# A change to a kernel

A Trainium2 kernel in Tile for eight cores. Each change is traced through the code before it is run; then its result is given, and at the end why.

## The inputs

From the reference program:

~~~python
kernel_name = 'mk_macaron_d1_jaxref_r8_c641a3'
~~~

The reference program's inputs, by name, type and shape, before any split over the cores:

~~~text
L0_attn_x: bfloat16 [4, 1024, 128]
L0_attn_gamma: bfloat16 [128]
L0_attn_w_q: bfloat16 [128, 1024]
L0_attn_w_kv: bfloat16 [128, 2048]
L0_attn_null_kv: bfloat16 [16, 4, 64]
L0_attn_q_scale: bfloat16 [64]
L0_attn_k_scale: bfloat16 [64]
L0_attn_w_out: bfloat16 [1024, 128]
L0_ffn_Wc: bfloat16 [128, 32, 4]
L0_ffn_bc: bfloat16 [32, 4]
L0_ffn_W1: bfloat16 [32, 4, 128, 32]
L0_ffn_b1: bfloat16 [32, 4, 32]
L0_ffn_W2: bfloat16 [32, 4, 128, 32]
L0_ffn_b2: bfloat16 [32, 4, 128]
~~~

## The kernel

This version passes the check below. Lines that stand in the diff are not repeated here, as marked.

~~~python
# ... lines 1 to 4 stand in the diff
from concourse.libnrt import PhysicalAddress
from concourse.kernels.custom_comms.operand import DstId, remote_transfer
from concourse.kernels.custom_comms.subchip_allgather import NODE, plan
from concourse.masks import make_identity
A = mybir.AluOpType
F = mybir.ActivationFunctionType
# ... lines 11 to 20 stand in the diff
        "L0_attn_x": (("core_a", "core_b"), "hbm", None),
        "L0_ffn_W1": (("core_a", "core_b", "hbm"), None, None, None),
        "L0_ffn_W2": (("core_a", "core_b", "hbm"), None, None, None),
# ... lines 24 to 63 stand in the diff
        for arm in tc.SwitchCoreId([mybir.EngineType.Pool], n=NODE):
            me = plan(2, arm.node_id_4 & 1)[arm.pa.phys]
            tr = []
            for par, w in enumerate(me.writes):
                pa = PhysicalAddress.from_phys(w.dst)
                src, dst = sends(me.rank, par)
                tr.append(
                    remote_transfer(
                        dst_ids=[DstId(rid=pa.rid, pnc=pa.pnc)],
                        dma_engine_mask=w.engines,
                        remote_sem=sem.sem,
                        src=src,
                        dst=dst,
                    )
                )
            cc.remote_dma_fused(tr)
# ... lines 80 to 147 stand in the diff
            n2 = cc.remote_dma_broadcast_einops(w2[:], w2t[:], remote_sem=s2, repeat="R p f -> S p R f")
            cc.wait_inc(s1, n1, acquire=[w1[:]])
            cc.wait_inc(s2, n2, acquire=[w2[:]])
        w1f = w1[:].rearrange("p r f -> p (r f)")
# ... lines 152 to 166 stand in the diff
            nc.sync.dma_start(
# ... lines 168 to 240 stand in the diff
            for t in range(4):
                nc.vector.bn_stats(st[:, t, :], x[:, t, :])
                nc.vector.bn_aggr(mv[:, t, :], st[:, t, :])
            r = wrk.tile([128, 4], FP, name=name + "r")
            if twice:
                nc.scalar.activation(r[:], mv[:, :, 1], F.Ln, scale=1.0 + EPS, bias=epst[:, 1:2])
            else:
                nc.scalar.activation(r[:], mv[:, :, 1], F.Ln, bias=epst[:, 0:1])
            nc.scalar.activation(r[:], r[:], F.Exp, scale=-0.5)
            xh = wrk.tile([128, 4, 128], BF, name=name + "xh")
            for t in range(4):
                nc.vector.tensor_scalar(
                    xh[:, t, :], x[:, t, :], mv[:, t, 0:1], r[:, t : t + 1], op0=A.subtract, op1=A.mult
                )
            return xh
        def transpose4(src, bank):
            for t in range(4):
                nc.tensor.transpose(bank[:, t, :], src[:, t, :], ident[:])
        def ffn(x, out, name):
            xh = layernorm(x, name, False)
            pt = bankA([128, 4, 128], BF)
            transpose4(xh, pt)
            xT = wrk.tile([128, 512], BF, name=name + "xT")
            nc.scalar.copy(xT[:], pt[:].rearrange("p t c -> p (t c)"))
            pl = bankA([128, 512])
            nc.tensor.matmul(pl[:], lhsT=wc[:], rhs=xT[:], start=True, stop=True)
            lt = wrk.tile([128, 16, 32], FP, name=name + "lt")
            nc.vector.scalar_tensor_tensor(
                lt[:],
                pl[:].rearrange("p (n t) -> p n t", t=32),
                bcf[:, 0:1],
                tie[:].unsqueeze(1).broadcast_to((128, 16, 32)),
                op0=A.add,
                op1=A.add,
            )
            mx = wrk.tile([128, 16], FP, name=name + "mx")
            nc.vector.tensor_reduce(mx[:], lt[:], axis=AX.X, op=A.max)
            pmT = wrk.tile([128, 4, 128], BF, name=name + "pmT")
            nc.vector.tensor_tensor(
                pmT[:].rearrange("p a (g t) -> p (a g) t", t=32),
                lt[:],
                mx[:].unsqueeze(2).broadcast_to((128, 16, 32)),
                op=A.is_equal,
            )
            pp = bankA([128, 4, 128], BF)
            transpose4(pmT, pp)
            pm = wrk.tile([128, 4, 128], BF, name=name + "pm")
            nc.scalar.copy(pm[:], pp[:])
            pt2 = wrk.tile([128, 128, 16], BF, name=name + "pt2")
            for g in range(4):
                bk = (bankO if g % 2 == 0 else bankP)([128, 4, 128])
                for t in range(4):
                    nc.tensor.matmul(
                        bk[:, t, :],
                        lhsT=xh[32 * g : 32 * g + 32, t, :],
                        rhs=pm[32 * g : 32 * g + 32, t, :],
                        start=True,
                        stop=True,
                        tile_position=(32 * g, 0),
                    )
                eng = nc.vector.tensor_copy if g % 2 == 0 else nc.scalar.copy
                eng(pt2[:, :, 4 * g : 4 * g + 4].rearrange("d e t -> d t e"), bk[:])
            rps = wrk.tile([128, 16, 128], BF, name=name + "rps")
            for q in range(4):
                bk = bankA([128, 8, 4, 16])
                nc.tensor.matmul(
                    bk[:].rearrange("p e s n -> p (e s n)"),
                    lhsT=b1[:],
                    rhs=onehot[:, q * 512 : (q + 1) * 512],
                    start=True,
                    stop=False,
                    skip_group_check=True,
                )
                for e in range(8):
                    ee = 8 * q + e
                    nc.tensor.matmul(
                        bk[:, e].rearrange("p s n -> p (s n)"),
                        lhsT=w1f[:, ee * 128 : (ee + 1) * 128],
                        rhs=pt2[:, 4 * ee : 4 * ee + 4, :].rearrange("p s n -> p (s n)"),
                        start=False,
                        stop=(e == 7),
                        skip_group_check=True,
                    )
                for s in range(4):
                    o = hb[32 * s : 32 * s + 32, 8 * q : 8 * q + 8, s, :]
                    i = bk[32 * s : 32 * s + 32, :, s, :]
                    if s % 2 == 0:
                        nc.vector.tensor_scalar_max(o, i, 0.0)
                    else:
                        nc.scalar.activation(o, i, F.Relu)
                b2k = (bankO if q % 2 == 0 else bankP)([128, 8, 4, 16])
                for e in range(8):
                    ee = 8 * q + e
                    nc.tensor.matmul(
                        b2k[:, e].rearrange("p s n -> p (s n)"),
                        lhsT=w2f[:, ee * 128 : (ee + 1) * 128],
                        rhs=hb[:, ee].rearrange("p s n -> p (s n)"),
                        start=True,
                        stop=True,
                    )
                eng = nc.vector.tensor_copy if q % 2 == 0 else nc.scalar.copy
                eng(
                    rps[:, :, 32 * q : 32 * q + 32].rearrange("d n e -> d e n"),
                    b2k[:].rearrange("p e s n -> p (e s) n"),
                )
            rts = wrk.tile([128, 16, 128], BF, name=name + "rts")
            for h in range(4):
                bk = bankA([128, 4, 128], BF)
                for j in range(4):
                    nc.tensor.transpose(bk[:, j, :], rps[:, 4 * h + j, :], ident[:])
                eng = nc.vector.tensor_copy if h % 2 == 0 else nc.scalar.copy
                eng(rts[:, 4 * h : 4 * h + 4, :], bk[:])
            res = bankP([128, 4, 128])
            for t in range(4):
                nc.tensor.matmul(
                    res[:, t, :], lhsT=pmT[:, t, :], rhs=b2[:], start=(t == 0), stop=False, skip_group_check=True
                )
            for g in range(4):
                for t in range(4):
                    nc.tensor.matmul(
                        res[32 * g : 32 * g + 32, t, :],
                        lhsT=pmT[:, t, 32 * g : 32 * g + 32],
                        rhs=rts[:, 4 * g + t, :],
                        start=False,
                        stop=True,
                        tile_position=(0, 32 * g),
                        skip_group_check=True,
# ... lines 368 to 537 stand in the diff
            nc,
            "x2",
            rec[:],
            lambda me, dst: (part[:, dst].rearrange("p t d -> p (t d)"), rec[:, me].rearrange("p t d -> p (t d)")),
        )
        x2 = wrk.tile([128, 4, 128], FP, name="x2")
# ... lines 544 to 550 stand in the diff
            n = cc.remote_dma_broadcast_einops(
                every[:], x3[:].rearrange("p t d -> p (t d)"), remote_sem=so, repeat="R p f -> S p R f"
            )
            cc.wait_inc(so, n, acquire=[every[:]])
        for b in range(4):
            for h in range(2):
                eng = nc.sync if h == 0 else nc.scalar
                eng.dma_start(
                    out=outs[0][b, h * 512 : (h + 1) * 512].rearrange("(t p) d -> p t d", p=128),
                    in_=every[:, 2 * b + h].rearrange("p (t d) -> p t d", d=128),
                )
~~~

## The check

Each version is built for the chip and then run in the instruction-level simulator with its race detector on. The run must end, and the outputs must be finite and agree with the reference within bounds. A version can fail by a data race, a semaphore race, a deadlock, NaN or inf, wrong values, a read of memory that it has not written, or a refusal by the build. The simulator fills memory that was never written with NaN and refuses most reads of bytes that still belong to an earlier tile. Tile gives a tile its slot at its first write; tiles of one tag take their slots in the order in which the code first writes them, while other ready work may be reordered; a deadlock over slots is found when the kernel is built. The race detector takes semaphore waits and drains, with what follows from them, as order. Queue order serves between TensorE's matmuls and transposes, except in the row-tile case below; on another engine it does not order a compute instruction's write after an earlier compute instruction's read, whatever the distance. It also counts as data races, when nothing orders them, two engines on one PSUM bank and 32-partition quadrant, reads included; two matmuls from different row tiles of one tiling mode into one bank and quadrant; and two Pool instructions in which different Q7 cores both read or both write the same 16 partitions, the cores being counted from each operand's start partition. A wait on an engine's compute instruction covers its earlier compute instructions. Most reads of SBUF or PSUM bytes last written under another tensor's name are refused, padding included.

## Change 1, to the kernel above

~~~diff
--- before.py
+++ after.py
@@ -1,4 +1,5 @@
 import math
+import ml_dtypes
 import numpy as np
 import concourse.bass as bass
 from concourse import mybir
@@ -11,10 +12,12 @@
 AX = mybir.AxisListType
 BF = mybir.dt.bfloat16
 FP = mybir.dt.float32
+NPBF = ml_dtypes.bfloat16
 HEADS, DH, N, D = 16, 64, 1024, 128
 SLOTS, PAIRS = 8, 4
-WID = [64, 128, 256, 512, 512, 512, 512, 512]
+KR = DH + 6
 EPS = 1e-5
+NEG = -30000.0
 GROUPS = [list(range(8))]
 def input_shard_spec():
     return {
@@ -24,40 +27,40 @@
     }
 def _slopes():
     start = 2.0 ** (-(2.0 ** (-(math.log2(HEADS) - 3.0))))
-    return np.array([start * start**i for i in range(HEADS)], dtype=np.float32)
-def _bias_cols():
-    cols, n = {}, 0
-    for s in range(SLOTS):
-        w = WID[s]
-        for c in range(N // w):
-            centre = c * w + w // 2
-            for u in range(8):
-                if 128 * u < (c + 1) * w:
-                    key = (s, centre - 128 * u)
-                    if key not in cols:
-                        cols[key] = n
-                        n += 1
-    return cols, n
+    return np.array([start * start**i for i in range(HEADS)], dtype=np.float32).astype(np.float64)
+def _split3(v):
+    hi = v.astype(NPBF)
+    r = v - hi.astype(np.float64)
+    mid = r.astype(NPBF)
+    lo = (r - mid.astype(np.float64)).astype(NPBF)
+    return np.stack([hi, mid, lo], axis=-1)
+AUG = PAIRS * 8 * 2 * 2 * 6
+C_MASK, C_M16, C_SEL, C_NUL, C_END = AUG, AUG + 128, AUG + 144, AUG + 272, AUG + 278
 def _tables():
     sl = _slopes()
-    cols, n = _bias_cols()
+    tab = np.zeros((2, 128, C_END), NPBF)
     p = np.arange(128)
-    bias = np.zeros((2, 128, n), np.float32)
-    for (s, delta), c in cols.items():
-        for h in range(2):
-            bias[h, :, c] = sl[2 * s + h] * (p - delta)
-    i = np.arange(N)
-    nul = np.zeros((2, 4, PAIRS, N), np.float32)
     for h in range(2):
-        for pr in range(PAIRS):
-            for hl in range(2):
-                s = 2 * pr + hl
-                w = WID[s]
-                q0 = (i // w) * w + w // 2
-                for k in range(2):
-                    nul[h, hl * 2 + k, pr] = sl[2 * s + h] * (k - 2 - q0) / 8.0
+        aug = np.ones((128, PAIRS, 8, 2, 2, 6), NPBF)
+        for s in range(SLOTS):
+            for u in range(8):
+                pos = _split3(sl[2 * s + h] * (128.0 * u + p))
+                aug[:, s // 2, u, 0, s % 2, 3:6] = pos
+                aug[:, s // 2, u, 1, s % 2, 0:3] = -pos
+        tab[h, :, :AUG] = aug.reshape(128, AUG)
+        tab[h, :, C_MASK:C_M16] = np.where(p[:, None] > p[None, :], NEG, 0.0).astype(NPBF)
+        row = np.arange(128)
+        tab[h, :, C_M16:C_SEL] = ((row[:, None] // 2) % 16 == np.arange(16)[None]).astype(NPBF)
+        for k in range(2):
+            for s in range(SLOTS):
+                r = k * 8 + s
+                tab[h, r, C_SEL:C_NUL] = ((row // 32 == s // 2) & (row // 16 % 2 == s % 2) & (row % 2 == k)).astype(NPBF)
+                tab[h, r, C_NUL : C_NUL + 3] = 1.0
+                tab[h, r, C_NUL + 3 : C_END] = _split3(np.array(sl[2 * s + h] * (k - 2.0)))
     tie = np.tile((np.arange(32, dtype=np.float32) * np.float32(1e-6 / 31.0))[None], (128, 1))
-    return bias, nul, tie, cols
+    oh = np.zeros((32, 32, 64), NPBF)
+    oh[np.arange(32), np.arange(32)] = 1.0
+    return tab, tie, oh.reshape(32, 2048)
 def _pair_exchange(tc, nc, name, out, sends):
     with tc.collective(replica_groups=GROUPS, shared_outs=[out], sems=1, stream=name) as cc:
         (sem,) = cc.sems
@@ -80,68 +83,57 @@
         cc.wait_inc(sem, 16, acquire=[out])
 def kernel(tc, ins, outs):
     nc = tc.nc
-    bias_np, nul_np, tie_np, bcols = _tables()
-    nbias = bias_np.shape[2]
-    bias_dr = nc.inline_tensor(bias_np, name="bias_tab")
-    nul_dr = nc.inline_tensor(nul_np, name="nul_tab")
+    tab_np, tie_np, oh_np = _tables()
+    tab_dr = nc.inline_tensor(tab_np, name="const_tab")
     tie_dr = nc.inline_tensor(tie_np, name="tie_tab")
-    oh = np.zeros((32, 32, 64), np.float32)
-    oh[np.arange(32), np.arange(32)] = 1.0
-    oh_dr = nc.inline_tensor(oh.reshape(32, 2048), name="oh_tab")
-    m4 = np.zeros((4, 2), np.float32)
-    m4[0:2, 0] = 1.0
-    m4[2:4, 1] = 1.0
-    m4_dr = nc.inline_tensor(m4, name="m4_tab")
+    oh_dr = nc.inline_tensor(oh_np, name="oh_tab")
     pid = nc.partition_id()
     half = pid % 2
     with (
         tc.sbuf_pool(name="cst", bufs=1) as cst,
         tc.sbuf_pool(name="wrk", bufs=1) as wrk,
         tc.sbuf_pool(name="rot", bufs=2) as rot,
-        tc.psum_pool(name="ps", bufs=1) as ps,
     ):
-        def bankA(shape, dt=FP):
-            return ps.tile(shape, dt, tag="A", name="bA", bufs=4)
-        def bankO(shape, dt=FP):
-            return ps.tile(shape, dt, tag="O", name="bO", bufs=2)
-        def bankP(shape, dt=FP):
-            return ps.tile(shape, dt, tag="P", name="bP", bufs=2)
-        def banksB(k, shape, dt=FP):
-            return [(bankO if i % 2 == 0 else bankP)(shape, dt) for i in range(k)]
         x0 = cst.tile([128, 4, 128], BF, name="x0")
+        w1l = cst.tile([128, 512], BF, name="w1l")
+        w2l = cst.tile([128, 512], BF, name="w2l")
         nc.sync.dma_start(out=x0[:], in_=ins["L0_attn_x"][0].rearrange("(t p) d -> p t d", p=128))
-        w1l = cst.tile([128, 512], BF, name="w1l")
         nc.scalar.dma_start(
+            out=w2l[:].rearrange("p (e f) -> p e f", f=32), in_=ins["L0_ffn_W2"].rearrange("e s d f -> d (e s) f")
+        )
+        nc.sync.dma_start(
             out=w1l[:].rearrange("p (e f) -> p e f", f=32), in_=ins["L0_ffn_W1"].rearrange("e s d f -> d (e s) f")
         )
-        w2l = cst.tile([128, 512], BF, name="w2l")
-        nc.sync.dma_start(
-            out=w2l[:].rearrange("p (e f) -> p e f", f=32), in_=ins["L0_ffn_W2"].rearrange("e s d f -> d (e s) f")
-        )
+        nc.scalar.preload_act_table_set("natural_log_exp_and_others")
+        ident = cst.tile([128, 128], BF, name="ident")
+        make_identity(nc, ident[:])
         wc = cst.tile([128, 128], BF, name="wc")
-        nc.scalar.dma_start(out=wc[:], in_=ins["L0_ffn_Wc"].rearrange("d e s -> d (e s)"))
+        nc.sync.dma_start(out=wc[:], in_=ins["L0_ffn_Wc"].rearrange("d e s -> d (e s)"))
         bcb = cst.tile([128, 1], BF, name="bcb")
         nc.sync.dma_start(out=bcb[:], in_=ins["L0_ffn_bc"].rearrange("e (s o) -> (e s) o", o=1))
         tie = cst.tile([128, 32], FP, name="tie")
-        nc.scalar.dma_start(out=tie[:], in_=tie_dr[:])
+        nc.sync.dma_start(out=tie[:], in_=tie_dr[:])
         b1 = cst.tile([32, 128], BF, name="b1")
         nc.sync.dma_start(out=b1[:], in_=ins["L0_ffn_b1"].rearrange("e s f -> e (s f)"))
         onehot = cst.tile([32, 2048], BF, name="onehot")
-        nc.gpsimd.dma_start(out=onehot[:], in_=oh_dr[:])
+        nc.sync.dma_start(out=onehot[:], in_=oh_dr[:])
         b2 = cst.tile([128, 128], BF, name="b2")
-        nc.scalar.dma_start(out=b2[:], in_=ins["L0_ffn_b2"].rearrange("e s d -> (e s) d"))
-        ident = cst.tile([128, 128], BF, name="ident")
-        make_identity(nc, ident[:])
-        nc.scalar.preload_act_table_set("natural_log_exp_and_others")
+        nc.sync.dma_start(out=b2[:], in_=ins["L0_ffn_b2"].rearrange("e s d -> (e s) d"))
+        epst = cst.tile([128, 2], FP, name="epst")
+        nc.vector.memset(epst[:, 0:1], EPS)
+        nc.vector.memset(epst[:, 1:2], EPS * EPS)
         hb = cst.tile([128, 32, 4, 16], BF, name="hb")
-        nc.gpsimd.memset(hb[:], 0.0)
+        nc.vector.memset(hb[:], 0.0)
+        KA = cst.tile([128, SLOTS, N], BF, name="KA")
+        QA = cst.tile([128, SLOTS, N], BF, name="QA")
         w1 = cst.tile([128, 8, 512], BF, name="w1")
         w2 = cst.tile([128, 8, 512], BF, name="w2")
         w2t = cst.tile([128, 512], BF, name="w2t")
-        pw = bankP([128, 4, 128], BF)
-        for e in range(4):
-            nc.tensor.transpose(pw[:, e, :], w2l[:, e * 128 : (e + 1) * 128], ident[:])
-        nc.vector.tensor_copy(w2t[:], pw[:].rearrange("p e d -> p (e d)"))
+        with tc.psum_pool(name="psw", bufs=1) as psw:
+            pw = psw.tile([128, 4, 128], BF, name="pw")
+            for e in range(4):
+                nc.tensor.transpose(pw[:, e, :], w2l[:, e * 128 : (e + 1) * 128], ident[:])
+            nc.scalar.copy(w2t[:], pw[:].rearrange("p e d -> p (e d)"))
         with tc.collective(replica_groups=GROUPS, shared_outs=[w1[:], w2[:]], sems=2, stream="w") as cc:
             s1, s2 = cc.sems
             n1 = cc.remote_dma_broadcast_einops(w1[:], w1l[:], remote_sem=s1, repeat="R p f -> S p R f")
@@ -152,15 +144,28 @@
         w2f = w2[:].rearrange("p r f -> p (r f)")
         def head_cols(ap2):
             return ap2.rearrange("c (s t d) -> c s t d", t=2, d=DH)[:, :, bass.ds(half, 1), :].rearrange("c s o d -> c s (o d)")
-        wq = cst.tile([128, 512], BF, name="wq")
-        wk = cst.tile([128, 512], BF, name="wk")
+        wkq = cst.tile([128, 2, 512], BF, name="wkq")
         wv = cst.tile([128, 512], BF, name="wv")
         for t, src in (
-            (wq, ins["L0_attn_w_q"][:, :]),
-            (wk, ins["L0_attn_w_kv"][:, 0:1024]),
-            (wv, ins["L0_attn_w_kv"][:, 1024:2048]),
+            (wkq[:, 0], ins["L0_attn_w_kv"][:, 0:1024]),
+            (wkq[:, 1], ins["L0_attn_w_q"][:, :]),
+            (wv[:], ins["L0_attn_w_kv"][:, 1024:2048]),
         ):
-            nc.sync.dma_start(out=t[:].rearrange("c (s d) -> c s d", d=DH), in_=head_cols(src))
+            nc.sync.dma_start(out=t.rearrange("c (s d) -> c s d", d=DH), in_=head_cols(src))
+        gam = cst.tile([128, 1], BF, name="gam")
+        nc.sync.dma_start(out=gam[:], in_=ins["L0_attn_gamma"].rearrange("(d o) -> d o", o=1))
+        tab = cst.tile([128, C_END], BF, name="tab")
+        nc.sync.dma_start(out=tab[:], in_=tab_dr[bass.ds(half, 1)].rearrange("o p c -> (o p) c"))
+        qs = cst.tile([64, 2], BF, name="qs")
+        nc.sync.dma_start(out=qs[:, 0:1], in_=ins["L0_attn_q_scale"].rearrange("(d o) -> d o", o=1))
+        nc.sync.dma_start(out=qs[:, 1:2], in_=ins["L0_attn_k_scale"].rearrange("(d o) -> d o", o=1))
+        nkv = cst.tile([16, 2, DH], BF, name="nkv")
+        nv = ins["L0_attn_null_kv"].rearrange("(s t) (k c) d -> k t s (c d)", t=2, c=2)
+        for k in range(2):
+            nc.sync.dma_start(
+                out=nkv[8 * k : 8 * k + 8].rearrange("s c d -> s (c d)"),
+                in_=nv[k, bass.ds(half, 1)].rearrange("o s f -> (o s) f"),
+            )
         wo = cst.tile([128, PAIRS, 128], BF, name="wo")
         wov = ins["L0_attn_w_out"].rearrange("(p l t d) m -> l t d p m", l=2, t=2, d=DH)
         for l in range(2):
@@ -168,73 +173,62 @@
                 out=wo[64 * l : 64 * l + 64],
                 in_=wov[l, bass.ds(half, 1)].rearrange("o d p m -> (o d) p m"),
             )
-        gam = cst.tile([128, 1], BF, name="gam")
-        nc.sync.dma_start(out=gam[:], in_=ins["L0_attn_gamma"].rearrange("(d o) -> d o", o=1))
-        qs = cst.tile([128, 2], BF, name="qs")
-        for l in range(2):
-            nc.sync.dma_start(out=qs[64 * l : 64 * l + 64, 0:1], in_=ins["L0_attn_q_scale"].rearrange("(d o) -> d o", o=1))
-            nc.sync.dma_start(out=qs[64 * l : 64 * l + 64, 1:2], in_=ins["L0_attn_k_scale"].rearrange("(d o) -> d o", o=1))
-        bias = cst.tile([128, nbias], FP, name="bias")
-        nc.sync.dma_start(out=bias[:], in_=bias_dr[bass.ds(half, 1)].rearrange("o p c -> (o p) c"))
-        nulf = cst.tile([4, PAIRS, N], FP, name="nulf")
-        nc.sync.dma_start(out=nulf[:], in_=nul_dr[bass.ds(half, 1)].rearrange("o r p c -> (o r) p c"))
-        m4t = cst.tile([4, 2], FP, name="m4t")
-        nc.sync.dma_start(out=m4t[:], in_=m4_dr[:])
-        nkv = cst.tile([4, 2, PAIRS, DH], BF, name="nkv")
-        nv = ins["L0_attn_null_kv"].rearrange("(p l t) (n k) d -> l t n k p d", l=2, t=2, k=2)
-        for l in range(2):
-            for k in range(2):
-                nc.sync.dma_start(
-                    out=nkv[2 * l : 2 * l + 2, k],
-                    in_=nv[l, bass.ds(half, 1), :, k].rearrange("o n p d -> (o n) p d"),
-                )
+        def consts():
+            nc.gpsimd.memset(KA[64:128], 0.0)
+            nc.gpsimd.memset(QA[64:128], 0.0)
+            nc.gpsimd.memset(NK[:], 0.0)
+            nc.gpsimd.memset(pn[:], 0.0)
+            nc.gpsimd.tensor_copy(
+                KQB[:, :, :, DH:KR], tab[:, 0:AUG].rearrange("p (a b) -> p a b", b=6).rearrange("p (q a) b -> p q a b", q=PAIRS)
+            )
+            nc.gpsimd.memset(vaug[:, :, :, DH : DH + 1], 1.0)
+            nc.gpsimd.memset(c8[:], 1.0)
+            qsf = cst.tile([64, 2], FP, name="qsf")
+            nc.gpsimd.tensor_copy(qsf[:], qs[:])
+            nc.gpsimd.tensor_tensor(c8[0:64], qsf[:, 0:1], qsf[:, 1:2], op=A.mult)
+            nc.gpsimd.tensor_scalar(c8[0:64], c8[0:64], 8.0, None, op0=A.mult)
+            nsq = cst.tile([16, DH], FP, name="nsq")
+            nc.gpsimd.tensor_tensor(nsq[:], nkv[:, 0], nkv[:, 0], op=A.mult)
+            nss = cst.tile([16, 1], FP, name="nss")
+            nc.vector.tensor_reduce(nss[:], nsq[:], axis=AX.X, op=A.add)
+            nc.vector.tensor_scalar_max(nss[:], nss[:], 1e-24)
+            nc.scalar.activation(nss[:], nss[:], F.Ln)
+            nc.scalar.activation(nss[:], nss[:], F.Exp, scale=-0.5)
+            ntok = cst.tile([16, KR], BF, name="ntok")
+            nc.vector.tensor_scalar(ntok[:, 0:DH], nkv[:, 0], nss[:, 0:1], None, op0=A.mult)
+            nc.vector.tensor_copy(ntok[:, DH:KR], tab[0:16, C_NUL:C_END])
+            nvb = cst.tile([16, DH + 1], BF, name="nvb")
+            nc.gpsimd.memset(nvb[:], 1.0)
+            nc.gpsimd.tensor_copy(nvb[:, 0:DH], nkv[:, 1])
+            bk = bankP([128, 16], BF)
+            nc.tensor.transpose(bk[0:KR, :], ntok[:], ident[0:16, 0:16])
+            nc.vector.tensor_copy(NK[0:KR, :], bk[0:KR, :])
+            bk = bankP([128, DH + 1])
+            nc.tensor.matmul(bk[:], lhsT=tab[0:16, C_SEL:C_NUL], rhs=nvb[:], start=True, stop=True)
+            vb = cst.tile([128, DH + 1], BF, name="vb")
+            nc.vector.tensor_copy(vb[:], bk[:])
+            nc.gpsimd.tensor_tensor(
+                VN[:].rearrange("r l t d -> r (l t) d"),
+                vb[:].unsqueeze(1).broadcast_to((128, 16, DH + 1)),
+                tab[:, C_M16:C_SEL].unsqueeze(2).broadcast_to((128, 16, DH + 1)),
+                op=A.mult,
+            )
+        KQB = cst.tile([128, PAIRS, 32, KR], BF, name="KQB")
+        vaug = cst.tile([128, 8, SLOTS, DH + 1], BF, name="vaug")
+        NK = cst.tile([128, 16], BF, name="NK")
+        VN = cst.tile([128, 2, 8, DH + 1], BF, name="VN")
+        pn = cst.tile([128, PAIRS, 128], BF, name="pn")
+        PNT = cst.tile([128, PAIRS, 128], BF, name="PNT")
+        c8 = cst.tile([128, 1], FP, name="c8")
+        gamf = cst.tile([128, 1], FP, name="gamf")
         bcf = cst.tile([128, 1], FP, name="bcf")
-        nc.gpsimd.tensor_copy(bcf[:], bcb[:])
-        gamf = cst.tile([128, 1], FP, name="gamf")
-        nc.gpsimd.tensor_copy(gamf[:], gam[:])
-        qsf = cst.tile([128, 2], FP, name="qsf")
-        nc.gpsimd.tensor_copy(qsf[:], qs[:])
-        cc_ = cst.tile([128, 1], FP, name="cc_")
-        nc.gpsimd.tensor_tensor(cc_[:], qsf[:, 0:1], qsf[:, 1:2], op=A.mult)
-        c2 = cst.tile([128, 1], FP, name="c2")
-        nc.gpsimd.tensor_tensor(c2[:], cc_[:], cc_[:], op=A.mult)
-        ind = cst.tile([128, 4], BF, name="ind")
-        nc.gpsimd.memset(ind[:], 0.0)
-        nc.gpsimd.memset(ind[0:64, 0:1], 1.0)
-        nc.gpsimd.memset(ind[64:128, 1:2], 1.0)
-        nc.gpsimd.tensor_copy(ind[0:64, 2:3], c2[0:64])
-        nc.gpsimd.tensor_copy(ind[64:128, 3:4], c2[64:128])
-        epst = cst.tile([128, 3], FP, name="epst")
-        nc.gpsimd.memset(epst[:, 0:1], EPS)
-        nc.gpsimd.memset(epst[:, 1:2], EPS * EPS)
-        nc.gpsimd.memset(epst[:, 2:3], math.log(8.0))
-        nulh = cst.tile([4, PAIRS, N], BF, name="nulh")
-        nc.gpsimd.tensor_copy(nulh[:], nulf[:])
-        null = cst.tile([4, PAIRS, N], BF, name="null")
-        nc.gpsimd.tensor_tensor(nulf[:], nulf[:], nulh[:], op=A.subtract)
-        nc.gpsimd.tensor_copy(null[:], nulf[:])
-        nksq = cst.tile([4, PAIRS, DH], FP, name="nksq")
-        nc.gpsimd.tensor_tensor(nksq[:], nkv[:, 0], nkv[:, 0], op=A.mult)
-        nkss = cst.tile([4, PAIRS], FP, name="nkss")
-        nc.vector.tensor_reduce(nkss[:], nksq[:], axis=AX.X, op=A.add)
-        nc.vector.tensor_scalar_max(nkss[:], nkss[:], 1e-24)
-        nc.scalar.activation(nkss[:], nkss[:], F.Ln)
-        nc.scalar.activation(nkss[:], nkss[:], F.Exp, scale=-0.5)
-        nkn = cst.tile([4, PAIRS, DH], FP, name="nkn")
-        nc.gpsimd.tensor_tensor(nkn[:], nkv[:, 0], nkss[:].unsqueeze(2).broadcast_to((4, PAIRS, DH)), op=A.mult)
-        nkb = cst.tile([4, PAIRS, 2, DH], BF, name="nkb")
-        vnb = cst.tile([4, PAIRS, 2, DH + 1], BF, name="vnb")
-        for l in range(2):
-            nc.gpsimd.tensor_scalar(nkb[:, :, l], nkn[:], m4t[:, l : l + 1], None, op0=A.mult)
-            nc.gpsimd.tensor_scalar(vnb[:, :, l, 0:DH], nkv[:, 1], m4t[:, l : l + 1], None, op0=A.mult)
-            nc.gpsimd.tensor_copy(vnb[:, :, l, DH], m4t[:, l : l + 1].broadcast_to((4, PAIRS)))
-        nkT = cst.tile([128, PAIRS, 4], BF, name="nkT")
-        pn = bankP([128, PAIRS, 4], BF)
-        for p in range(PAIRS):
-            nc.tensor.transpose(pn[:, p, :], nkb[:, p].rearrange("r l d -> r (l d)"), ident[0:4, 0:4])
-        nc.vector.tensor_copy(nkT[:], pn[:])
-        vaug = cst.tile([128, 8, SLOTS, DH + 1], BF, name="vaug")
-        nc.gpsimd.memset(vaug[:, :, :, DH : DH + 1], 1.0)
+        nc.vector.tensor_copy(bcf[:], bcb[:])
+        def ffn_banks(ps):
+            return [
+                lambda shape, dt=FP, tag=tag, n=n: ps.tile(shape, dt, tag=tag, name="b" + tag, bufs=n)
+                for tag, n in (("A", 4), ("O", 2), ("P", 2))
+            ]
+        bankA = bankO = bankP = None
         def layernorm(x, name, twice):
             st = wrk.tile([128, 4, nc.vector.BN_STATS_DIM], FP, name=name + "st")
             mv = wrk.tile([128, 4, 2], FP, name=name + "mv")
@@ -368,170 +362,231 @@
                     )
             nc.vector.scalar_tensor_tensor(out[:], res[:], 0.5, x[:], op0=A.mult, op1=A.add)
         x1 = wrk.tile([128, 4, 128], FP, name="x1")
-        ffn(x0, x1, "f1")
-        xn = layernorm(x1, "at", True)
-        pt = bankA([128, 4, 128], BF)
-        transpose4(xn, pt)
-        xTo = wrk.tile([128, 512], BF, name="xTo")
-        nc.vector.tensor_scalar(xTo[:], pt[:].rearrange("p t c -> p (t c)"), gamf[:, 0:1], None, op0=A.mult)
-        XT = wrk.tile([128, 2, 512], BF, name="XT")
-        _pair_exchange(tc, nc, "x1", XT[:], lambda me, dst: (xTo[:], XT[:, me, :]))
-        XTf = XT[:].rearrange("p h c -> p (h c)")
-        KT = wrk.tile([128, PAIRS, N], BF, name="KT")
-        QT = wrk.tile([128, PAIRS, N], BF, name="QT")
-        QR = wrk.tile([128, PAIRS, N], BF, name="QR")
+        with tc.psum_pool(name="psf1", bufs=1) as ps:
+            bankA, bankO, bankP = ffn_banks(ps)
+            ffn(x0, x1, "f1")
+            consts()
+            nc.vector.tensor_copy(gamf[:], gam[:])
+            xn = layernorm(x1, "at", True)
+            pt = bankA([128, 4, 128], BF)
+            transpose4(xn, pt)
+            xTo = wrk.tile([128, 512], BF, name="xTo")
+            nc.vector.tensor_scalar(xTo[:], pt[:].rearrange("p t c -> p (t c)"), gamf[:, 0:1], None, op0=A.mult)
+            XT = wrk.tile([128, 2, 512], BF, name="XT")
+            _pair_exchange(tc, nc, "x1", XT[:], lambda me, dst: (xTo[:], XT[:, me, :]))
+            XTf = XT[:].rearrange("p h c -> p (h c)")
         OT = wrk.tile([128, PAIRS, N], BF, name="OT")
-        rk = wrk.tile([128, PAIRS, 8, 2], FP, name="rk")
-        def prep_v(u):
-            bk = bankP([128, 512])
-            nc.tensor.matmul(bk[:], lhsT=XTf[:, u * 128 : (u + 1) * 128], rhs=wv[:], start=True, stop=True)
-            nc.vector.tensor_copy(vaug[:, u, :, 0:DH], bk[:].rearrange("p (s d) -> p s d", d=DH))
-        def prep_pair(p):
-            sl = slice(p * 128, (p + 1) * 128)
-            sq = rot.tile([128, N], BF, name="sq")
-            sk = rot.tile([128, N], BF, name="sk")
-            for h in range(2):
-                c = slice(h * 512, h * 512 + 512)
-                bk = bankP([128, 512])
-                nc.tensor.matmul(bk[:], lhsT=wk[:, sl], rhs=XTf[:, c], start=True, stop=True)
-                nc.vector.tensor_copy(KT[:, p, c], bk[:])
-                bk = bankP([128, 512])
-                nc.tensor.matmul(bk[:], lhsT=wq[:, sl], rhs=XTf[:, c], start=True, stop=True)
-                nc.vector.tensor_copy(QR[:, p, c], bk[:])
-                nc.gpsimd.tensor_tensor(sk[:, c], KT[:, p, c], KT[:, p, c], op=A.mult)
-                nc.gpsimd.tensor_tensor(sq[:, c], QR[:, p, c], QR[:, p, c], op=A.mult)
-            ss = bankP([128, 8, 4])
-            sskp = bankP([128, 8, 2])
-            for u in range(8):
-                uc = slice(u * 128, (u + 1) * 128)
-                nc.tensor.matmul(sskp[:, u, :], lhsT=sk[:, uc], rhs=ind[:, 0:2], start=True, stop=True)
-                nc.tensor.matmul(ss[:, u, :], lhsT=sq[:, uc], rhs=ind[:], start=True, stop=True)
-            nn = rot.tile([128, 2, 8, 2], FP, name="nn")
-            nc.vector.tensor_scalar_max(nn[:, 0], sskp[:], 1e-24)
-            nc.vector.tensor_scalar_max(nn[:, 1], ss[:, :, 0:2], 1e-24)
-            nc.scalar.activation(nn[:], nn[:], F.Ln)
-            nc.scalar.activation(rk[:, p], nn[:, 0], F.Exp, scale=-0.5, bias=epst[:, 2:3])
-            rq = rot.tile([128, 8, 2], FP, name="rq")
-            nc.scalar.activation(rq[:], nn[:, 1], F.Exp, scale=-0.5)
-            rqh = rot.tile([128, 2, 8, 2], BF, name="rqh")
-            nc.gpsimd.tensor_copy(rqh[:, 0], rq[:])
-            nc.gpsimd.tensor_tensor(rqh[:, 1], rq[:], rqh[:, 0], op=A.subtract)
-            rqb = rot.tile([128, 2, 8, 2, DH], BF, name="rqb")
-            nc.gpsimd.tensor_copy(
-                rqb[:].rearrange("p a u l d -> p (a u l) d"),
-                rqh[:].rearrange("p a u l -> p (a u l)").unsqueeze(2).broadcast_to((128, 32, DH)),
-            )
-            for h in range(2):
-                bk = bankP([128, 512])
-                for t in range(4):
-                    for a in range(2):
+        rl = wrk.tile([128, PAIRS, 2, 2, 4], FP, name="rl")
+        part = wrk.tile([128, 2, 4, 128], BF, name="part")
+        with tc.psum_pool(name="psa", bufs=1) as ps:
+            def bankS():
+                return ps.tile([128, 2, 512], FP, tag="S", name="bS", bufs=2)
+            def bankO(shape, dt=FP):
+                return ps.tile(shape, dt, tag="O", name="bO", bufs=2)
+            def bankP(shape, dt=FP):
+                return ps.tile(shape, dt, tag="P", name="bP", bufs=2)
+            def prep_v(u):
+                bk = bankO([128, 512]) if u < 4 else bankP([128, 512])
+                nc.tensor.matmul(bk[:], lhsT=XTf[:, u * 128 : (u + 1) * 128], rhs=wv[:], start=True, stop=True)
+                eng = nc.scalar.copy if u < 4 else nc.vector.tensor_copy
+                eng(vaug[:, u, :, 0:DH], bk[:].rearrange("p (s d) -> p s d", d=DH))
+            def prep_a(p, uu, early=False):
+                bk = bankP([128, 8, DH])
+                for i in range(2):
+                    u = 2 * uu + i
+                    nc.tensor.matmul(
+                        bk[:, 4 * i : 4 * i + 4, :].rearrange("p a d -> p (a d)"),
+                        lhsT=XTf[:, u * 128 : (u + 1) * 128],
+                        rhs=wkq[:, :, p * 128 : (p + 1) * 128],
+                        start=True,
+                        stop=True,
+                    )
+                sq = rot.tile([128, 8, DH], FP, name="sq")
+                nc.scalar.activation(sq[:], bk[:], F.Square)
+                ss = rot.tile([128, 8], FP, name="ss")
+                nc.vector.tensor_reduce(ss[:], sq[:], axis=AX.X, op=A.add)
+                nc.vector.tensor_scalar_max(ss[:], ss[:], 1e-24)
+                rr = rot.tile([128, 8], FP, name="rr")
+                nc.scalar.activation(rr[:], ss[:], F.Ln)
+                nc.scalar.activation(rr[:], rr[:], F.Exp, scale=-0.5)
+                nc.vector.tensor_tensor(
+                    KQB[:, p, 8 * uu : 8 * uu + 8, 0:DH], bk[:], rr[:].unsqueeze(2).broadcast_to((128, 8, DH)), op=A.mult
+                )
+            def prep_b(p, uu, early=False):
+                bk = bankP([128, 2, 2, 2, 128], BF)
+                for kq in range(2):
+                    for l in range(2):
+                        for i in range(2):
+                            nc.tensor.transpose(
+                                bk[0:KR, kq, l, i, :], KQB[:, p, 8 * uu + 4 * i + 2 * kq + l, :], ident[:]
+                            )
+                c = slice(uu * 256, uu * 256 + 256)
+                nc.vector.tensor_copy(
+                    KA[0:KR, 2 * p : 2 * p + 2, c], bk[0:KR, 0].rearrange("r l i c -> r l (i c)")
+                )
+                nc.vector.tensor_scalar(
+                    QA[0:KR, 2 * p : 2 * p + 2, c],
+                    bk[0:KR, 1].rearrange("r l i c -> r l (i c)"),
+                    c8[0:KR, 0:1],
+                    None,
+                    op0=A.mult,
+                )
+            def null_keys(p, qb):
+                bk = bankP([128, 2, 4, 2])
+                for l in range(2):
+                    s = 2 * p + l
+                    for t in range(4):
+                        c = qb * 512 + t * 128
                         nc.tensor.matmul(
-                            bk[:, t * 128 : (t + 1) * 128],
-                            lhsT=rqb[:, a, 4 * h + t].rearrange("p l d -> p (l d)"),
-                            rhs=ident[:],
-                            start=(a == 0),
-                            stop=(a == 1),
+                            bk[:, l, t, :], lhsT=QA[:, s, c : c + 128], rhs=NK[:, s :: 8], start=True, stop=True
                         )
-                c = slice(h * 512, h * 512 + 512)
-                nc.vector.scalar_tensor_tensor(QT[:, p, c], QR[:, p, c], cc_[:, 0:1], bk[:], op0=A.mult, op1=A.mult)
-        def attend(p, qb):
-            q0 = qb * 512
-            sn = bankA([4, 512])
-            nc.tensor.matmul(sn[:], lhsT=nkT[:, p, :], rhs=QT[:, p, q0 : q0 + 512], start=True, stop=False)
-            nc.tensor.matmul(sn[:], lhsT=ident[0:4, 0:4], rhs=nulh[:, p, q0 : q0 + 512], start=False, stop=False)
-            nc.tensor.matmul(sn[:], lhsT=ident[0:4, 0:4], rhs=null[:, p, q0 : q0 + 512], start=False, stop=True)
-            pnl = rot.tile([4, 512], BF, name="pnl")
-            nc.scalar.activation(pnl[:], sn[:], F.Exp, scale=8.0)
-            O = [bankO([128, 4, DH + 1]) for _ in range(2)]
-            for l in range(2):
-                for t in range(4):
-                    nc.tensor.matmul(
-                        O[l][:, t, :],
-                        lhsT=pnl[:, t * 128 : (t + 1) * 128],
-                        rhs=vnb[:, p, l, :],
-                        start=(t == 0),
-                        stop=False,
-                        skip_group_check=True,
-                    )
-            nu = 4 * (qb + 1)
-            for u in range(nu):
+                nc.scalar.activation(
+                    pn[:, p, 32 * p : 32 * p + 32].rearrange("q (l t k) -> q l t k", l=2, k=2)[:, :, 4 * qb : 4 * qb + 4, :],
+                    bk[:],
+                    F.Exp,
+                )
+                bt = bankP([128, 128], BF)
+                nc.tensor.transpose(bt[:], pn[:, p, :], ident[:])
+                nc.vector.tensor_copy(PNT[:, p, :], bt[:])
+            steps = [(p, qb, u) for p in range(PAIRS) for qb in range(2) for u in range(4 * qb + 3, -1, -1)]
+            live = {}
+            def emit_s(i):
+                p, qb, u = steps[i]
+                q0 = qb * 512
                 c0 = max(0, 128 * u - q0)
                 w = 512 - c0
-                S = [bankA([128, 512]) for _ in range(2)]
-                for l in range(2):
-                    r = slice(64 * l, 64 * l + 64)
-                    nc.tensor.matmul(
-                        S[l][:, 0:w],
-                        lhsT=KT[r, p, u * 128 : (u + 1) * 128],
-                        rhs=QT[r, p, q0 + c0 : q0 + 512],
-                        start=True,
-                        stop=True,
-                        tile_position=(64 * l, 0),
-                    )
+                diag = 128 * u >= q0
+                S = bankS()
                 for l in range(2):
                     s = 2 * p + l
-                    P = rot.tile([128, 512], BF, name="P", bufs=6)
-                    a = c0
-                    while a < 512:
-                        b = min(512, (a // WID[s] + 1) * WID[s])
-                        ch = (q0 + a) // WID[s]
-                        col = bcols[(s, ch * WID[s] + WID[s] // 2 - 128 * u)]
-                        nc.scalar.activation(
-                            P[:, a - c0 : b - c0],
-                            S[l][:, a - c0 : b - c0],
-                            F.Exp,
-                            scale=rk[:, p, u, l : l + 1],
-                            bias=bias[:, col : col + 1],
+                    m = diag and p == 0
+                    nc.tensor.matmul(
+                        S[:, l, 0:w],
+                        lhsT=KA[:, s, u * 128 : (u + 1) * 128],
+                        rhs=QA[:, s, q0 + c0 : q0 + 512],
+                        start=True,
+                        stop=not m,
+                        skip_group_check=True,
+                    )
+                    if m:
+                        nc.tensor.matmul(
+                            S[:, l, 0:128],
+                            lhsT=ident[:],
+                            rhs=tab[:, C_MASK:C_M16],
+                            start=False,
+                            stop=True,
+                            skip_group_check=True,
                         )
-                        a = b
-                    if 128 * u >= q0:
-                        nc.gpsimd.affine_select(
-                            P[:, 0:128],
-                            P[:, 0:128],
-                            pattern=[[1, 128]],
-                            compare_op=A.is_ge,
-                            fill=0.0,
-                            base=0,
-                            channel_multiplier=-1,
+                P = rot.tile([128, 2, 512], BF, name="P", bufs=4)
+                nc.scalar.activation(P[:, :, 0:w], S[:, :, 0:w], F.Exp)
+                if diag and p > 0:
+                    nc.gpsimd.affine_select(
+                        P[:, :, 0:128],
+                        P[:, :, 0:128],
+                        pattern=[[0, 2], [1, 128]],
+                        compare_op=A.is_ge,
+                        fill=0.0,
+                        base=0,
+                        channel_multiplier=-1,
+                    )
+                live[i] = (P, c0)
+            def emit_pv(i):
+                p, qb, u = steps[i]
+                P, c0 = live.pop(i)
+                if u == 4 * qb + 3:
+                    O = [bankO([128, 4, DH + 1]) for _ in range(2)]
+                    live["O"] = O
+                    for l in range(2):
+                        nc.tensor.matmul(
+                            O[l][:].rearrange("q t d -> q (t d)"),
+                            lhsT=PNT[:, p, :],
+                            rhs=VN[:, l, 4 * qb : 4 * qb + 4, :].rearrange("r t d -> r (t d)"),
+                            start=True,
+                            stop=False,
+                            skip_group_check=True,
                         )
+                O = live["O"]
+                for l in range(2):
                     for t in range(c0 // 128, 4):
                         nc.tensor.matmul(
                             O[l][:, t, :],
-                            lhsT=P[:, t * 128 - c0 : t * 128 - c0 + 128],
-                            rhs=vaug[:, u, s, :],
+                            lhsT=P[:, l, t * 128 - c0 : t * 128 - c0 + 128],
+                            rhs=vaug[:, u, 2 * p + l, :],
                             start=False,
-                            stop=(u == 4 * qb + t),
+                            stop=(u == 0),
                             skip_group_check=True,
                         )
-            On = rot.tile([128, 4, 2, DH], BF, name="On")
-            for l in range(2):
-                rl = rot.tile([128, 4], FP, name="rl")
-                nc.vector.reciprocal(rl[:], O[l][:, :, DH])
-                nc.vector.tensor_tensor(
-                    On[:, :, l, :], O[l][:, :, 0:DH], rl[:].unsqueeze(2).broadcast_to((128, 4, DH)), op=A.mult
-                )
-            bk = bankP([128, 4, 128], BF)
-            for t in range(4):
-                nc.tensor.transpose(bk[:, t, :], On[:, t].rearrange("p l d -> p (l d)"), ident[:])
-            nc.vector.tensor_copy(OT[:, p, q0 : q0 + 512], bk[:].rearrange("p t c -> p (t c)"))
-        prep_pair(0)
-        for u in range(8):
-            prep_v(u)
-        for p in range(PAIRS):
-            attend(p, 0)
-            if p + 1 < PAIRS:
-                prep_pair(p + 1)
-            attend(p, 1)
-        part = wrk.tile([128, 2, 4, 128], BF, name="part")
-        for qb in range(2):
-            bk = bankP([128, 4, 128])
-            for t in range(4):
-                for p in range(PAIRS):
-                    c = qb * 512 + t * 128
-                    nc.tensor.matmul(
-                        bk[:, t, :], lhsT=OT[:, p, c : c + 128], rhs=wo[:, p, :], start=(p == 0), stop=(p == PAIRS - 1)
-                    )
-            nc.vector.tensor_copy(part[:, qb], bk[:])
+            def normalise(p, qb):
+                O = live["O"]
+                On = rot.tile([128, 4, 2, DH], BF, name="On")
+                for l in range(2):
+                    nc.vector.reciprocal(rl[:, p, qb, l], O[l][:, :, DH])
+                    nc.vector.tensor_tensor(
+                        On[:, :, l, :],
+                        O[l][:, :, 0:DH],
+                        rl[:, p, qb, l].unsqueeze(2).broadcast_to((128, 4, DH)),
+                        op=A.mult,
+                    )
+                return On
+            def to_ot(p, qb, On):
+                bk = bankP([128, 4, 128], BF)
+                for t in range(4):
+                    nc.tensor.transpose(bk[:, t, :], On[:, t].rearrange("p l d -> p (l d)"), ident[:])
+                nc.vector.tensor_copy(OT[:, p, qb * 512 : qb * 512 + 512], bk[:].rearrange("p t c -> p (t c)"))
+            extra = {}
+            def at(i, f, *a):
+                extra.setdefault(i, []).append((f, a))
+            base = {}
+            for i, (p, qb, u) in enumerate(steps):
+                base.setdefault((p, qb), i)
+            at(0, prep_a, 0, 2)
+            at(1, prep_b, 0, 2)
+            at(1, prep_a, 0, 3)
+            at(2, prep_b, 0, 3)
+            for u in range(4, 8):
+                at(u - 3, prep_v, u)
+            at(3, null_keys, 0, 1)
+            for p in range(PAIRS):
+                b = base[(p, 1)]
+                if p + 1 < PAIRS:
+                    f = base[(p, 0)] + (3 if p == 0 else 0)
+                    span = [f + 1, f + 3, f + 5, f + 7] if p else [f + 1, f + 3, f + 4, f + 6]
+                    for uu in range(4):
+                        at(span[uu], prep_a, p + 1, uu)
+                        at(span[uu] + 2, prep_b, p + 1, uu)
+                    at(base[(p + 1, 0)] - 2, null_keys, p + 1, 0)
+                    at(base[(p + 1, 1)] - 2, null_keys, p + 1, 1)
+            for u in range(2):
+                prep_a(0, u, True)
+            for u in range(2):
+                prep_b(0, u, True)
+            for u in range(4):
+                prep_v(u)
+            null_keys(0, 0)
+            emit_s(0)
+            emit_s(1)
+            pend = []
+            for i, (p, qb, u) in enumerate(steps):
+                emit_pv(i)
+                if u == 0:
+                    pend.append((i, p, qb, normalise(p, qb)))
+                if i + 2 < len(steps):
+                    emit_s(i + 2)
+                for f, a in extra.get(i, []):
+                    f(*a)
+                if pend and pend[0][0] < i:
+                    to_ot(*pend.pop(0)[1:])
+            for e in pend:
+                to_ot(*e[1:])
+            for qb in range(2):
+                bk = bankP([128, 4, 128])
+                for t in range(4):
+                    for p in range(PAIRS):
+                        c = qb * 512 + t * 128
+                        nc.tensor.matmul(
+                            bk[:, t, :], lhsT=OT[:, p, c : c + 128], rhs=wo[:, p, :], start=(p == 0), stop=(p == PAIRS - 1)
+                        )
+                nc.vector.tensor_copy(part[:, qb], bk[:])
         rec = wrk.tile([128, 2, 4, 128], BF, name="rec")
         _pair_exchange(
             tc,
@@ -544,7 +599,9 @@
         nc.vector.tensor_tensor(x2[:], rec[:, 0], rec[:, 1], op=A.add)
         nc.vector.tensor_tensor(x2[:], x2[:], x1[:], op=A.add)
         x3 = wrk.tile([128, 4, 128], BF, name="x3")
-        ffn(x2, x3, "f2")
+        with tc.psum_pool(name="psf2", bufs=1) as ps:
+            bankA, bankO, bankP = ffn_banks(ps)
+            ffn(x2, x3, "f2")
         every = wrk.tile([128, 8, 512], BF, name="every")
         with tc.collective(replica_groups=GROUPS, shared_outs=[every[:]], sems=1, stream="o") as cc:
             (so,) = cc.sems
~~~

### Trace

1. Hunks in order.
   - Imports and constants: `KR = 70`, `NEG`, and `WID` removed.
   - `_tables`: one bf16 `tab` of `C_END` columns, where `AUG` = 4·8·2·2·6 = 768 and `C_END` = 768+278 = 1046. The table `oh` becomes bf16.
   - Setup: the kernel-wide PSUM pool is replaced by `psw`, `psf1`, `psa` and `psf2`. `KA` and `QA` `[128, 8, 1024]` are added, and several loads move between queues.
   - Loads: `wkq` fuses the K and Q weights, `nkv` becomes `[16, 2, 64]`, and `tab` is loaded by `half`.
   - `consts()` replaces the inline constant work. It writes `KA[64:128]`, `QA[64:128]`, `NK`, `pn`, `KQB[..., 64:70]`, `c8`, `vaug` and `VN`.
   - Attention is rewritten as `steps`, `emit_s`, `emit_pv` and `extra`, with PSUM tags S, O and P.
   - `ffn` f2 moves into `psf2`.

2. Does the bias algebra hold? K rows carry ones in 64:67 and the split position in 67:70. Q rows carry the negated split position, then ones. `c8` is 1.0 on rows 64:70 after `memset(c8[:], 1.0)`, and only `c8[0:64]` is rescaled. The product adds slope·(k−q), which is correct. `KQB` index `8 * uu + 4 * i + 2 * kq + l` equals 4u+2kq+l, the table's order.

3. Are the null keys in the right rows? Column r = 8k+s of `NK` is read as `NK[:, s :: 8]`, giving k = 0, 1. A row of `PNT` is 32p+16l+2t+k, so `(row // 2) % 16` is 8l+t, which matches `VN`'s `(l t)`. The other columns of `pn` come from `memset(pn[:], 0.0)`. The mapping closes.

4. Is the onehot load still legal on `nc.sync`? A casting DMA is restricted to GpSimd, but `oh_np` and `tab_np` are bf16 in `NPBF` and their tiles are `BF`. No cast remains.

5. PSUM: an S tile is 2·512·4 = 4096 B, two banks, with two buffers, so 4 banks. O takes 2 and P takes 2, for 8 in all. `ffn_banks` gives 4+2+2 = 8. The pools are opened one after another.

6. SBUF: `cst` is near 101 KB (`KA` and `QA` 32 KB, `KQB` 17.9 KB, `w1` and `w2` 16 KB, `vaug` 8.3 KB). `wrk` is near 67 KB and `rot` near 15 KB. The total near 183 KB leaves ample room below about 208 KiB.

7. Can slots deadlock? Each P tile is evacuated without needing another P tile. `normalise` is traced before the next pair of O tiles is written. An S tile is released by its `Exp`. In code order at most two `P` tiles of four are live: step i+1 and i+2. `On` has two slots, and `to_ot` follows one step later. No cycle appears.

8. Do the accumulation groups interfere? Each O tile has one bank. Its first matmul covers all 260 columns with `start=True`, and later ones use `start=False`. In S, the two `l` halves lie in separate banks, and the mask matmul adds to the first 128 columns after the `start=True` matmul. TensorE completes matmuls in program order, as the Trainium skill's tensor-engine page states. `prep_a`'s two starts in one bank touch disjoint columns and accumulate nothing.

9. Who writes `KA` and `QA` before `emit_s` reads them? `memset(KA[64:128], 0.0)` and `memset(QA[64:128], 0.0)` cover rows 64:128 only. Rows 0:64 have a single writer, `prep_b(p, uu)`, for slots 2p and 2p+1 and columns 256·uu to 256·uu+255.
   Before the loop, `prep_b(0, 0)` and `prep_b(0, 1)` fill columns 0:512 of pair 0.

10. First trips. The steps are 0..3 = (0,0,3..0) and 4..11 = (0,1,7..0).
    - Before the loop: `emit_s(0)` is u=3, columns 384:512 of both. `emit_s(1)` is u=2, columns 256:384 of `KA`. Both are written.
    - i=0: `emit_s(2)`, then the extras `prep_a(0, 2)`.
    - i=1: `emit_s(3)`, then `prep_b(0, 2)` (columns 512:768), `prep_a(0, 3)`, `prep_v(4)`.
    - i=2: `emit_pv(2)`, then `emit_s(4)`, and only afterwards the extras of 2, among them `prep_b(0, 3)`.

11. What does `emit_s(4)` read? Step 4 is p=0, qb=1, u=7: q0=512, c0=896−512=384, w=128. The lhsT is `KA[:, 0, 896:1024]` and the rhs is `QA[:, 0, 896:1024]`, all 128 rows. Columns 768:1024 of rows 0:64 are written only by `prep_b(0, 3)`.
    The body places `emit_s(i + 2)` above `for f, a in extra.get(i, [])`, and `at(2, prep_b, 0, 3)` is an extra of trip 2. So the matmul precedes the write in program order.

12. Could Tile reorder the write ahead? Dependencies are drawn from traced accesses in code order. The later `prep_b` write becomes a write after this read and must wait for it. No earlier writer of those rows exists: `consts` touches 64:128, and `prep_b(0, 0)` to `prep_b(0, 2)` stop at column 768. `cst` has one slot per tile, and `KA` has its slot already from the memset. The bytes are therefore never written when the matmul reads them, on every schedule.

13. Is the same slip present later? For p=1, `emit_s(12)` is traced at i=10. `prep_b(1, 0)` and `prep_b(1, 1)` stand at 6 and 8 (`span` = 4, 6, 7, 9, plus 2). `emit_s(16)` at i=14 follows `prep_b(1, 3)` at 11. Pair 2's `prep_b` calls stand at 15, 17, 19 and 21, before `emit_s(24)` at 22. Only step 4 is early. `null_keys(0, 1)` at 3 follows `prep_b(0, 3)` at 2, and `emit_pv(4)` follows that.

14. Weighing. Layout, space, banks and slots hold as traced. One certain fault remains: `emit_s(4)` reads rows 0:64 of columns 896:1024 in `KA` and `QA` before any instruction writes them. The simulator holds NaN there, so a NaN report is the alternative face of the same fault, but the first event is the read of unwritten memory. The forecast is a failure by that read.

Verdict before the run: it reads memory that it has not written, or goes out of bounds (chance of passing: 4 in 100).

### Result

The version read memory that it had not written, or went out of bounds.

~~~text
concourse.bass_interp.WorkerFailure: Worker process crashed during simulation: 1 (exit code 1), 2 (exit code 1), 3 (exit code 1), 4 (exit code 1), 5 (exit code 1), 6 (exit code 1), 7 (exit code 1), 8 (exit code 1)
Worker 1 raised RuntimeError: Attempt to read data for sbuf tensor KA_139 (id: 18) accessed memory that's partially uninitialized
(The other workers' errors are in this exception's `raised`, and on stderr.)
~~~

## Trying a fix

Step 11 found it: the partially uninitialized `KA_139` is `KA`, read by `emit_s(4)` before `prep_b(0, 3)`. Same slip: `at(u - 3, prep_v, u)` puts `prep_v(7)` in trip 4, after `emit_pv(4)` reads `vaug[:, 7]`. Both writers must move one trip earlier.

~~~diff
--- before.py
+++ after.py
@@ -543,7 +543,7 @@
             at(1, prep_b, 0, 2)
             at(1, prep_a, 0, 3)
-            at(2, prep_b, 0, 3)
+            at(1, prep_b, 0, 3)
             for u in range(4, 8):
-                at(u - 3, prep_v, u)
+                at(u - 4, prep_v, u)
             at(3, null_keys, 0, 1)
             for p in range(PAIRS):
~~~

`prep_b(0, 3)` now follows `prep_a(0, 3)` in trip 1, ahead of `emit_s(4)` in trip 2. `prep_v(4)` to `prep_v(7)` fall in trips 0 to 3, each before its `emit_pv`. No tile is added, and the two P slots are still used one after another. What remains is a race or wrong value elsewhere in the large rewrite, hidden by the early stop; a pass is likely. Chance of passing: 83 in 100.

The patched version passed the check.

The run confirms that the two moved lines together cure both early reads; neither was tested alone, nor was the patched version run on a chip. "Both writers must move one trip earlier" is too strong: placing the extras loop above `emit_pv(i)` would also put `prep_b(0, 3)` and `prep_v(7)` ahead of their readers. The patch moves `prep_v(4)` to `prep_v(6)` as well, already in time, and gives up no part of the change.

## Why change 1 failed

The rule, from code and message, is that a matmul's read must follow a write of its bytes. Tile keeps the traced order between a read and a later write of the same bytes, so a producer traced too late waits for its reader. The same rule decides the second fault, in `vaug`, which the first one hid and which was not run separately.

Before the change the order of calls protected both: `prep_pair(0)` and all eight `prep_v` calls stood ahead of the first `attend`, and `prep_pair(p + 1)` ahead of `attend(p + 1, 0)`.

A chip would be harmed too (not run): by the code's order, the matmuls take whatever SBUF holds, giving wrong scores and wrong weighted values.

The trace in hindsight. Steps 9 to 12 decided it: `prep_b(0, 3)` as the only writer of rows 0:64 in columns 768:1024, and `emit_s(i + 2)` standing above the extras. Their numbers recount.

Step 14 is false in its count, "One certain fault remains", though its forecast held. There are two. `prep_v(7)` is registered at 7 − 3 = 4, and before it only column 64 of each head in `vaug[:, 7]` had been written, by `memset(vaug[:, :, :, DH : DH + 1], 1.0)`. Step 10 listed `prep_v(4)`, yet no step followed the series to u = 7. The patched version has neither fault.

The result settles that the read is refused; it names unwritten memory rather than NaN.

To carry over. When work is deferred into per-trip extras of a software pipeline, for each producer compare its trip with the trip of the first consumer, including where in the trip each stands, and do so for every deferred producer to its last index, here `prep_b` and `prep_v` alike.
